# A change to a kernel

A Trainium2 kernel in Tile for eight cores. Each change is traced through the code before it is run; then its result is given, and at the end why.

## The kernel

This version passes the check below.

~~~python
import numpy as np
import concourse.bass as bass
from concourse import mybir
from concourse.masks import make_identity
F32 = mybir.dt.float32
BF = mybir.dt.bfloat16
HF = mybir.dt.float16
ACT = mybir.ActivationFunctionType
OP = mybir.AluOpType
AX = mybir.AxisListType.X
GROUPS = [list(range(8))]
H = 512
CAP = 96
NJ = CAP // 16
EC = 8 * CAP
NEG = -30000.0
def input_shard_spec():
    return {"L0_attn_x": (("core_a", "core_b"), None, None)}
def kernel(tc, ins, outs):
    nc = tc.nc
    from contextlib import ExitStack
    with ExitStack() as ctx:
        _body(tc, nc, ins, outs, ctx)
def _body(tc, nc, ins, outs, ctx):
    wp = ctx.enter_context(tc.sbuf_pool(name="wp", bufs=1))
    wk = ctx.enter_context(tc.sbuf_pool(name="wk", bufs=2))
    pp = ctx.enter_context(tc.psum_pool(name="pp", bufs=1))
    def T(shape, dt, name, tag=None):
        return wp.tile(shape, dt, name=name, tag=tag or name)
    def W(shape, dt, tag, bufs=2):
        return wk.tile(shape, dt, name=tag, tag=tag, bufs=bufs)
    def PS(shape=None, dt=F32, tag="pm"):
        return pp.tile(shape or [128, 512], dt, name=tag, tag=tag, bufs=2)
    def PF(shape=None, dt=F32):
        return PS(shape, dt, "pf")
    def PA():
        return pp.tile([128, 2, 512], F32, name="pa", tag="pa", bufs=2)
    def evac(eng, out, in_, scale=None, bias=None):
        if eng == "A":
            nc.scalar.activation(
                out=out, in_=in_, func=ACT.Identity if (bias is not None) else ACT.Copy,
                scale=1.0 if scale is None else scale, **({"bias": bias} if bias is not None else {}),
            )
        elif scale is None and bias is None:
            nc.vector.tensor_copy(out=out, in_=in_)
        elif bias is None:
            nc.vector.tensor_scalar(out=out, in0=in_, scalar1=scale, scalar2=None, op0=OP.mult)
        else:
            nc.vector.tensor_scalar(out=out, in0=in_, scalar1=scale, scalar2=bias, op0=OP.mult, op1=OP.add)
    blocks = []
    def open_block():
        blocks.append(tc.block(schedule_with_timeline_sim=True))
        blocks[-1].__enter__()
    def close_block():
        blocks.pop().__exit__(None, None, None)
    ENG = [mybir.EngineType.PE, mybir.EngineType.Activation, mybir.EngineType.DVE, mybir.EngineType.Pool, mybir.EngineType.SP]
    open_block()
    x_in = ins["L0_attn_x"]
    x_t = T([128, 4, H], BF, "x_t")
    for i in range(2):
        nc.sync.dma_start(out=x_t[:, 2 * i:2 * i + 2, :], in_=x_in[0, i * 256:(i + 1) * 256, :].rearrange("(t p) f -> p t f", p=128))
    pid_v = nc.vector.partition_id()
    ev_v = nc.s_assert_within(nc.vector.snap((pid_v // 2) * 2), 0, 6)
    half_v = nc.vector.snap(pid_v % 2)
    peer_v = nc.s_assert_within(nc.vector.snap(ev_v + 1 - half_v), 0, 7)
    own_v = nc.s_assert_within(nc.vector.snap(half_v * 256), 0, 256)
    oth_v = nc.s_assert_within(nc.vector.snap((1 - half_v) * 256), 0, 256)
    own2_v = nc.s_assert_within(nc.vector.snap(half_v * 2), 0, 2)
    pid_a = nc.scalar.partition_id()
    own2_g = nc.s_assert_within(nc.gpsimd.snap((nc.gpsimd.partition_id() % 2) * 2), 0, 2)
    pid_sp = nc.sync.partition_id()
    half_sp = nc.sync.snap(pid_sp % 2)
    own_off = nc.sync.snap(half_sp * 256)
    oth_off = nc.sync.snap((1 - half_sp) * 256)
    wqkvT = T([128, 3, 4, 256], BF, "wqkvT")
    for i, n in enumerate(("Wk", "Wq", "Wv")):
        nc.sync.dma_start_transpose(out=wqkvT[:, i], in_=ins["L0_ffn_" + n][bass.ds(own_off, 256), :])
    x_own = T([128, 2, H], BF, "x_own")
    nc.sync.dma_start(out=x_own[:], in_=x_in[0, bass.ds(own_off, 256), :].rearrange("(t p) f -> p t f", p=128))
    def behind(ld, after):
        if after is not None:
            tc.add_manual_dep(ld.ins, after.ins.name, mybir.DependencyInfo(mybir.DependencyClass.Sync, mybir.DependencyReason.DATA),
                              reason="keep the DMA queues free for the exchange")
    def load_w(name, k0, nk, cols, tag, after=None):
        t = T([128, nk, cols], BF, "w_%s_%d" % (name, k0), tag)
        behind(nc.sync.dma_start(out=t[:], in_=ins[name][k0 * 128:(k0 + nk) * 128, :].rearrange("(k p) f -> p k f", p=128)), after)
        return t
    rows = np.zeros((8, 128, 4), np.float32)
    for r in range(8):
        rows[r, :, 1] = float(r % 2)
        rows[r, :, 2] = 256.0 * (1 - r % 2)
    tab = nc.inline_tensor(rows)
    percore = T([128, 4], F32, "percore")
    hflag, decb = percore[:, 1:2], percore[:, 2:3]
    warm = T([1, 1], F32, "warm")
    nc.vector.memset(warm[:], 0.0)
    nc.scalar.activation(out=warm[:], in_=warm[:], func=ACT.Exp)
    vr1 = T([4, 128], BF, "vr1")
    nc.scalar.dma_start(out=vr1[:], in_=ins["L0_ffn_w_ln1"][:].rearrange("(c p) -> c p", p=128))
    nc.scalar.dma_start(out=percore[:], in_=tab[bass.ds(pid_a, 1), :, :].rearrange("o p f -> (o p) f"))
    def bcast_load(name, after=None):
        t = T([128, H], BF, "b_" + name)
        behind(nc.sync.dma_start(out=t[:], in_=ins[name][None, :].to_broadcast([128, H])), after)
        return t
    vec_names = ["L0_ffn_w_ln2", "L0_attn_tm_g", "L0_attn_tm_b", "L0_attn_cm_g", "L0_attn_cm_b", "L0_attn_time_first", "L0_attn_time_decay"]
    vrow = T([28, 128], BF, "vrow")
    for i, n in enumerate(vec_names):
        nc.scalar.dma_start(out=vrow[4 * i:4 * i + 4, :], in_=ins[n][:].rearrange("(c p) -> c p", p=128))
    wr_n = T([8, H], BF, "wr_n")
    nc.scalar.dma_start(out=wr_n[:], in_=ins["L0_ffn_Wr"][:, :])
    ln1g, ln1b = bcast_load("L0_attn_ln1_g"), bcast_load("L0_attn_ln1_b")
    woT = T([128, 4, H], BF, "woT")
    pe_sp = bass.ds(pid_sp, 1)
    wgT = T([128, 4, 1024], BF, "wgT")
    wuT = T([128, 4, 1024], BF, "wuT")
    wdT = T([128, 8, H], BF, "wdT")
    for i, off in enumerate((own_off, oth_off)):
        nc.sync.dma_start_transpose(out=woT[:, 2 * i:2 * i + 2, :], in_=ins["L0_ffn_Wo"][:, bass.ds(off, 256)])
    nc.sync.dma_start_transpose(out=wgT[:], in_=ins["L0_ffn_Wg"][pe_sp, :, :].rearrange("o t f -> (o t) f"))
    nc.sync.dma_start_transpose(out=wuT[:], in_=ins["L0_ffn_Wu"][pe_sp, :, :].rearrange("o t f -> (o t) f"))
    nc.sync.dma_start_transpose(out=wdT[:], in_=ins["L0_ffn_Wd"][pe_sp, :, :].rearrange("o t f -> (o t) f"))
    rwv = load_w("L0_attn_Wv", 0, 4, 512, "rwv")
    rwo = load_w("L0_attn_Wo", 0, 4, 512, "rwo")
    bo_r = T([1, H], BF, "bo_r")
    nc.sync.dma_start(out=bo_r[:], in_=ins["L0_attn_bo"][None, :])
    ident = T([128, 128], BF, "ident")
    make_identity(nc, ident[:])
    mhalf = T([128, 4], F32, "mhalf")
    nc.gpsimd.memset(mhalf[:], -0.5)
    wsrc = T([128, 512], BF, "wsrc")
    nc.vector.memset(wsrc[:], 0.0)
    def order(ld, prev):
        tc.add_manual_dep(ld.ins, prev.ins.name, mybir.DependencyInfo(mybir.DependencyClass.Sync, mybir.DependencyReason.DATA),
                          reason="engine order")
    def pe_warm(n, src, pool, prev=None):
        ps = pool()
        for i in range(n):
            m = nc.tensor.matmul(ps[:, 0:512], src[:, 0:128], src[:, 0:512], start=True, stop=True)
            if prev is not None and i == 0:
                order(m, prev)
    pe_warm(13, wsrc, PF)
    def stats(src_ap, mv_ap):
        st = W([128, 6], F32, "bnst", 4)
        nc.vector.bn_stats(out=st[:], in_=src_ap)
        nc.vector.bn_aggr(out=mv_ap, in_=st[:])
    def rstd(out, var, eps, n=1):
        t = W([128, 4], F32, "rst", 4)
        nc.gpsimd.tensor_scalar(out=t[:, 0:n], in0=var, scalar1=1.0, scalar2=eps, op0=OP.mult, op1=OP.add)
        nc.gpsimd.tensor_tensor(out=out, in0=t[:, 0:n], in1=mhalf[:, 0:n], op=OP.pow)
    I32 = mybir.dt.int32
    def rstd_v(out, var, eps, n):
        x = W([128, 2], F32, "nx", 2)
        y = W([128, 2], F32, "ny", 2)
        z = W([128, 2], F32, "nz", 2)
        x, y, z = x[:, 0:n], y[:, 0:n], z[:, 0:n]
        first = nc.vector.tensor_scalar(out=x, in0=var, scalar1=1.0, scalar2=eps, op0=OP.mult, op1=OP.add)
        nc.vector.tensor_scalar(out=z.bitcast(I32), in0=x.bitcast(I32), scalar1=1, scalar2=None, op0=OP.logical_shift_right)
        nc.vector.tensor_scalar(out=y.bitcast(I32), in0=z.bitcast(I32), scalar1=-1, scalar2=0x5F3759DF, op0=OP.mult, op1=OP.add)
        for it in range(2):
            nc.vector.scalar_tensor_tensor(out=z, in0=y, scalar=-0.5, in1=x, op0=OP.mult, op1=OP.mult)
            nc.vector.tensor_tensor(out=z, in0=z, in1=y, op=OP.mult)
            nc.vector.scalar_tensor_tensor(out=out if it else y, in0=z, scalar=1.5, in1=y, op0=OP.add, op1=OP.mult)
        return first
    mv0 = T([128, 4, 5], F32, "mv0")
    ah = T([128, 4, H], BF, "ah")
    def chain(out, var, e2, n):
        t = W([128, 4], F32, "rst", 4)
        nc.gpsimd.tensor_scalar(out=t[:, 0:n], in0=var, scalar1=1.0 + e2, scalar2=e2 * 1e-5, op0=OP.mult, op1=OP.add)
        nc.gpsimd.tensor_tensor(out=out, in0=t[:, 0:n], in1=mhalf[:, 0:n], op=OP.pow)
    for t0 in (0, 2):
        for t in (t0, t0 + 1):
            stats(x_t[:, t, :], mv0[:, t, 0:2])
        chain(mv0[:, t0:t0 + 2, 4], mv0[:, t0:t0 + 2, 1], 1e-5, 2)
    for t in range(4):
        nc.vector.tensor_scalar(out=ah[:, t, :], in0=x_t[:, t, :], scalar1=mv0[:, t, 0:1], scalar2=mv0[:, t, 4:5],
                                op0=OP.subtract, op1=OP.mult)
    rstd(mv0[:, :, 2], mv0[:, :, 1], 1e-5, 4)
    chain(mv0[:, :, 3], mv0[:, :, 1], 1e-12, 4)
    mvo = T([128, 2, 5], F32, "mvo")
    nc.gpsimd.tensor_copy(out=mvo[:], in_=mv0[:, bass.ds(own2_g, 2), :])
    m01 = T([128, 128], BF, "m01")
    nc.gpsimd.memset(m01[:], 1.0)
    nc.gpsimd.affine_select(out=m01[:], in_=m01[:], compare_op=OP.is_ge, fill=0.0, base=0, pattern=[[1, 128]], channel_multiplier=-1)
    tri = T([128, 128], BF, "tri")
    nc.gpsimd.memset(tri[:], 0.0)
    nc.gpsimd.affine_select(out=tri[:], in_=tri[:], compare_op=OP.is_ge, fill=1.0, base=0, pattern=[[-1, 128]], channel_multiplier=1)
    ones = T([128, 128], BF, "ones")
    nc.gpsimd.memset(ones[:], 1.0)
    tio = T([128, 256], F32, "tio")
    nc.gpsimd.iota(tio[:], pattern=[[-1, 256]], base=255, channel_multiplier=0, allow_small_or_imprecise_dtypes=True)
    iop = T([128, CAP, 8], BF, "iop")
    nc.gpsimd.iota(iop[:], pattern=[[1, CAP], [0, 8]], base=0, channel_multiplier=0, allow_small_or_imprecise_dtypes=True)
    ident16 = T([128, 128], HF, "ident16")
    nc.gpsimd.tensor_copy(out=ident16[:], in_=ident[:])
    ps = PS([128, 4], BF)
    nc.tensor.transpose(ps[:], vr1[:], ident[0:4, 0:4])
    w1v = T([128, 4], F32, "w1v")
    nc.vector.tensor_copy(out=w1v[:], in_=ps[:])
    pe_warm(3, wsrc, PF)
    ahT = T([128, 4, H], BF, "ahT")
    for t0 in range(0, 4, 2):
        ps = PS([128, 4, 256], BF)
        for t in range(2):
            if t0 + t:
                pe_warm(1, wsrc, PF)
            for c in range(4):
                nc.tensor.transpose(ps[:, c, t * 128:(t + 1) * 128], ah[:, t0 + t, c * 128:(c + 1) * 128], ident[:])
        for c in range(4):
            evac(("VVVA" if t0 == 0 else "VAVA")[c], ahT[:, c, t0 * 128:(t0 + 2) * 128], ps[:, c, :], scale=w1v[:, c:c + 1])
    vt_ps = PF([128, 28], BF)
    nc.tensor.transpose(vt_ps[:], vrow[:], ident[0:28, 0:28])
    vec = T([128, 7, 4], F32, "vec")
    nc.vector.tensor_copy(out=vec[:].rearrange("p a b -> p (a b)"), in_=vt_ps[:])
    w2v, tmg, tmb, cmg, cmb, tfv, tdv = [vec[:, i, :] for i in range(7)]
    omtf = T([128, 4], F32, "omtf")
    nc.gpsimd.tensor_scalar(out=omtf[:], in0=tfv, scalar1=-1.0, scalar2=1.0, op0=OP.mult, op1=OP.add)
    wo_n = T([128, 4, H], BF, "wo_n", "ah")
    for i, off in enumerate((own_off, oth_off)):
        nc.sync.dma_start(out=wo_n[:, :, i * 256:(i + 1) * 256], in_=ins["L0_ffn_Wo"][:, bass.ds(off, 256)].rearrange("(r p) f -> p r f", p=128))
    kT = T([128, 2, H], BF, "kT")
    qT = T([128, 2, H], BF, "qT")
    vv = T([128, 4, 8, 33], BF, "vv")
    nc.gpsimd.memset(vv[:, :, :, 32:33], 1.0)
    def qk_proj(c, pool):
        for m, dst in ((0, kT), (1, qT)):
            ps = pool()
            for k in range(4):
                nc.tensor.matmul(ps[:], wqkvT[:, m, k, c * 128:(c + 1) * 128], ahT[:, k, :], start=k == 0, stop=k == 3)
            evac("AV"[m], dst[:, c, :], ps[:])
    def v_proj(t0):
        ps = PF([128, 2, 256])
        for t in range(2):
            for k in range(4):
                nc.tensor.matmul(ps[:, t, :], ahT[:, k, (t0 + t) * 128:(t0 + t + 1) * 128], wqkvT[:, 2, k, :], start=k == 0, stop=k == 3)
        evac("V", vv[:, t0:t0 + 2, :, 0:32], ps[:].rearrange("p t (h d) -> p t h d", d=32))
    hN = T([128, 4, 256], BF, "hN")
    scale = 32.0 ** -0.5
    mm = nc.tensor.matmul
    SK = dict(skip_group_check=True)
    rcs = T([128, 4, 4, 2, 1], F32, "rcs")
    def attn_scores(ul, kq, qq):
        pt = {}
        for kbs in ((0,), (1, 3), (2,)):
            pa = PA()
            spans = []
            o = 0
            for kb in kbs:
                spans.append((kb, o))
                o += 512 - kb * 128
            for j in range(2):
                g = 32 * (2 * ul + j)
                for n, (kb, o0) in enumerate(spans):
                    w = 512 - kb * 128
                    mm(pa[:, j, o0:o0 + w], kq(g, kb * 128, kb * 128 + 128), qq(g, kb * 128, 512), start=n == 0,
                       stop=n == len(spans) - 1, **SK)
            p = W([128, 2, o], BF, "p%d" % kbs[0], 2)
            nc.scalar.activation(out=p[:], in_=pa[:, :, 0:o], func=ACT.Exp, scale=scale)
            for kb, o0 in spans:
                pt[kb] = (p, o0)
                nc.vector.tensor_tensor(out=p[:, :, o0:o0 + 128], in0=p[:, :, o0:o0 + 128],
                                        in1=m01[:].unsqueeze(1).to_broadcast([128, 2, 128]), op=OP.mult)
        return pt
    def attn_av(pt, vh, rc, hn):
        ou = PS([128, 4, 2, 33])
        first = True
        for j in range(2):
            for qt in range(4):
                for kb in range(qt + 1):
                    p, o0 = pt[kb]
                    a = o0 + (qt - kb) * 128
                    mm(ou[:, qt, j, :], p[:, j, a:a + 128], vh(kb, j), start=first, stop=kb == qt, **SK)
                    first = False
        nc.vector.reciprocal(out=rc, in_=ou[:, :, :, 32:33])
        nc.vector.tensor_tensor(out=hn.rearrange("p q (h d) -> p q h d", d=32),
                                in0=ou[:, :, :, 0:32], in1=rc.to_broadcast([128, 4, 2, 32]), op=OP.mult)
    def scores(u):
        c = u // 2
        return attn_scores(u % 2, lambda g, a, b: kT[g:g + 32, c, a:b], lambda g, a, b: qT[g:g + 32, c, a:b])
    def av(u, pt):
        attn_av(pt, lambda kb, j: vv[:, kb, 2 * u + j, :], rcs[:, u], hN[:, :, u * 64:(u + 1) * 64])
    kq_dram = nc.dram_tensor("kq_scratch", [2, 256, H], BF)
    hT = T([128, 4, 256], BF, "hT")
    hpay = T([128, 512], BF, "hpay")
    def heads_out():
        pss = [PS([128, H], BF) for _ in range(2)]
        for c in range(2):
            for t in range(4):
                nc.tensor.transpose(pss[c][:, t * 128:(t + 1) * 128], hN[:, t, c * 128:(c + 1) * 128], ident[:])
        for c in range(2):
            nc.vector.tensor_copy(out=hpay[:, c * 256:(c + 1) * 256], in_=pss[c][:, bass.ds(oth_v, 256)])
        for c in range(2):
            nc.vector.tensor_copy(out=hT[:, c, :], in_=pss[c][:, bass.ds(own_v, 256)])
    def exact_attention():
        maskw = T([128, 896], BF, "maskw")
        nc.gpsimd.memset(maskw[:], 0.0)
        nc.gpsimd.affine_select(out=maskw[:], in_=maskw[:], compare_op=OP.is_ge, fill=NEG, base=384, pattern=[[-1, 896]], channel_multiplier=1)
        for m, src in ((0, kT), (1, qT)):
            nc.sync.dma_start(out=kq_dram[m].rearrange("(c p) t -> p c t", p=128), in_=src[:])
        with tc.For_i(0, 8) as h:
            kqh = W([32, 2, H], BF, "p0", 2)
            nc.sync.dma_start(out=kqh[:], in_=kq_dram[:, bass.ds(h * 32, 32), :].rearrange("m p t -> p m t"))
            vh = W([128, 4, 32], BF, "tm", 2)
            nc.vector.tensor_copy(out=vh[:], in_=vv[:, :, bass.ds(h, 1), 0:32].rearrange("p k o d -> p k (o d)"))
            with tc.For_i(0, 4) as qt:
                qh = W([32, 128], BF, "aff", 2)
                nc.vector.tensor_copy(out=qh[:], in_=kqh[:, 1, bass.ds(qt * 128, 128)])
                ps = PF()
                mm(ps[:], qh[:], kqh[:, 0, :], start=True, stop=True)
                sc = W([128, H], F32, "p1", 2)
                nc.vector.tensor_tensor(out=sc[:], in0=ps[:], in1=maskw[:, bass.ds(384 - qt * 128, 512)], op=OP.add)
                st = W([128, 4], F32, "rst", 4)
                nc.vector.tensor_reduce(out=st[:, 0:1], in_=sc[:], axis=AX, op=OP.max)
                nc.vector.tensor_scalar(out=st[:, 1:2], in0=st[:, 0:1], scalar1=-scale, scalar2=None, op0=OP.mult)
                pr = W([128, H], BF, "p2", 2)
                nc.scalar.activation(out=pr[:], in_=sc[:], func=ACT.Exp, scale=scale, bias=st[:, 1:2], accum_out=st[:, 2:3])
                nc.vector.reciprocal(out=st[:, 3:4], in_=st[:, 2:3])
                ps = PF([128, H], BF)
                for kb in range(4):
                    nc.tensor.transpose(ps[:, kb * 128:(kb + 1) * 128], pr[:, kb * 128:(kb + 1) * 128], ident[:])
                prT = W([128, H], BF, "p2", 2)
                nc.vector.tensor_copy(out=prT[:], in_=ps[:])
                ps = PS([128, 32])
                for kb in range(4):
                    mm(ps[:], prT[:, kb * 128:(kb + 1) * 128], vh[:, kb, :], start=kb == 0, stop=kb == 3)
                nc.vector.tensor_scalar(out=hN[:, bass.ds(qt, 1), bass.ds(h * 32, 32)].rearrange("p o d -> p (o d)"), in0=ps[:],
                                        scalar1=st[:, 3:4], scalar2=None, op0=OP.mult)
    qk_proj(0, PS)
    pts = [scores(0)]
    v_proj(0)
    v_proj(2)
    qk_proj(1, PF)
    for u in range(1, 4):
        pts.append(scores(u))
        av(u - 1, pts[u - 1])
    av(3, pts[3])
    okc = T([128, 32], F32, "okc")
    okd = T([128, 32], F32, "okd")
    cnt = T([128, 1], F32, "cnt")
    cntb = T([128, 1], BF, "cntb")
    flag = T([1, 1], mybir.dt.int32, "flag")
    rcf = rcs[:].rearrange("p a b c d -> p (a b c d)")
    nc.vector.tensor_scalar(out=okc[:], in0=rcf, scalar1=1e-30, scalar2=None, op0=OP.is_ge)
    nc.vector.scalar_tensor_tensor(out=okd[:], in0=rcf, scalar=1e30, in1=okc[:], op0=OP.is_le, op1=OP.mult, accum_out=cnt[:])
    nc.vector.tensor_copy(out=cntb[:], in_=cnt[:])
    ps = PS([1, 1])
    nc.tensor.matmul(ps[:], cntb[:], ones[:, 0:1], start=True, stop=True)
    nc.vector.tensor_copy(out=flag[:], in_=ps[:])
    heads_out()
    wrT = T([128, 4, 8], HF, "wrT")
    ps = PF([128, 4, 8], BF)
    for k in range(4):
        nc.tensor.transpose(ps[:, k, :], wr_n[:, k * 128:(k + 1) * 128], ident[0:8, 0:8])
    for k in range(4):
        evac("V", wrT[:, k, :], ps[:, k, :], scale=w2v[:, k:k + 1])
    def affine_ln(src, mean, rs, g, b, dst):
        t = W([128, H], HF, "aff", 2)
        nc.gpsimd.tensor_scalar(out=t[:], in0=src, scalar1=mean, scalar2=rs, op0=OP.subtract, op1=OP.mult)
        nc.vector.tensor_tensor(out=t[:], in0=t[:], in1=g[:], op=OP.mult)
        nc.vector.tensor_tensor(out=t[:], in0=t[:], in1=b[:], op=OP.add)
        mv = W([128, 2], F32, "affmv", 2)
        stats(t[:], mv[:])
        rr = W([128, 1], F32, "affr", 2)
        rstd(rr[:], mv[:, 1:2], 1e-12)
        nc.vector.tensor_scalar(out=dst, in0=t[:], scalar1=mv[:, 0:1], scalar2=rr[:], op0=OP.subtract, op1=OP.mult)
    def to_chan(src, dst, g, b, engs):
        for c in range(4):
            ps = PF([128, 256], HF)
            for t in range(2):
                nc.tensor.transpose(ps[:, t * 128:(t + 1) * 128], src[:, t, c * 128:(c + 1) * 128], ident16[:])
            evac(engs[c], dst[:, c, 1:257], ps[:], scale=g[:, c:c + 1], bias=b[:, c:c + 1])
    xlh = T([128, 2, H], HF, "xlh")
    for t in range(2):
        affine_ln(x_own[:, t, :], mvo[:, t, 0:1], mvo[:, t, 3:4], ln1g, ln1b, xlh[:, t, :])
    xn = T([128, 2, H], HF, "xn")
    for t in range(2):
        nc.gpsimd.tensor_scalar(out=xn[:, t, :], in0=x_own[:, t, :], scalar1=mvo[:, t, 0:1], scalar2=mvo[:, t, 2:3],
                                op0=OP.subtract, op1=OP.mult)
    xlT = T([128, 4, 257], HF, "xlT")
    to_chan(xlh, xlT, tmg, tmb, "VVVV")
    okv = nc.values_load(flag[0:1, 0:1], engines=ENG, min_val=0, max_val=4096)
    close_block()
    with tc.If(okv < 4096, preferred_fallthrough_block=False):
        exact_attention()
        heads_out()
    open_block()
    hrec = T([128, 8, 512], BF, "hrec")
    with tc.collective(replica_groups=GROUPS, shared_outs=[hrec[:]], sems=1, stream="moe") as cc:
        inc = cc.remote_dma_broadcast_einops(hrec[:], hpay[:],
                                             remote_sem=cc.sems[0], repeat="R p f -> S p R f")
        cc.wait_inc(cc.sems[0], inc, acquire=[hrec[:]])
    w2h = T([128, 4, 8], HF, "w2h")
    ps = PF([128, 4, 8])
    for c in range(4):
        for k in range(4):
            nc.tensor.matmul(ps[:, c, :], wo_n[:, k, c * 128:(c + 1) * 128], wrT[:, k, :], start=k == 0, stop=k == 3)
    nc.vector.tensor_copy(out=w2h[:], in_=ps[:])
    xnT = T([128, 4, 256], HF, "xnT")
    for c0 in range(0, 4, 2):
        ps = PF([128, 2, 256], HF)
        for c in range(2):
            for t in range(2):
                nc.tensor.transpose(ps[:, c, t * 128:(t + 1) * 128], xn[:, t, (c0 + c) * 128:(c0 + c + 1) * 128], ident16[:])
        evac("V", xnT[:, c0:c0 + 2, :], ps[:])
    decbias = T([128, 4], F32, "decbias")
    nc.vector.tensor_scalar(out=decbias[:], in0=tdv, scalar1=decb, scalar2=None, op0=OP.mult)
    dec = T([128, 4, 256], HF, "dec")
    for c in range(4):
        nc.scalar.activation(out=dec[:, c, :], in_=tio[:], func=ACT.Exp, scale=tdv[:, c:c + 1], bias=decbias[:, c:c + 1])
    pay1 = T([128, 8], F32, "pay1")
    def rwv_proj(c, prev=None):
        ps = PF([128, 256])
        for k in range(4):
            m = nc.tensor.matmul(ps[:], rwv[:, k, c * 128:(c + 1) * 128], xlT[:, k, 1:257], start=k == 0, stop=k == 3)
            if prev is not None and k == 0:
                order(m, prev)
        jk = W([128, 256], F32, "jk", 1)
        nc.vector.scalar_tensor_tensor(out=jk[:], in0=ps[:], scalar=1.0, in1=dec[:, c, :], op0=OP.mult, op1=OP.mult,
                                       accum_out=pay1[:, c:c + 1])
    rwv_proj(0)
    rwv_proj(1)
    mixT = T([128, 4, 256], HF, "mixT")
    for c in range(4):
        tm = W([128, 256], HF, "tm", 2)
        nc.vector.tensor_scalar(out=tm[:, 1:256], in0=xlT[:, c, 1:256], scalar1=omtf[:, c:c + 1], scalar2=None, op0=OP.mult)
        nc.vector.scalar_tensor_tensor(out=mixT[:, c, 1:256], in0=xlT[:, c, 2:257], scalar=tfv[:, c:c + 1], in1=tm[:, 1:256], op0=OP.mult, op1=OP.add)
    h_arrived = nc.vector.tensor_copy(out=hT[:, 2:4, :], in_=hrec[:, bass.ds(peer_v, 1), :].rearrange("p o (c t) -> p (o c) t", c=2))
    ssq = T([128, 2], F32, "ssq")
    r2 = T([128, 2], F32, "r2")
    xr = T([128, 2, H], BF, "xr")
    lg = PF([128, 2, 8])
    for t in range(2):
        for k in range(4):
            nc.tensor.matmul(lg[:, t, :], xnT[:, k, t * 128:(t + 1) * 128], wrT[:, k, :], start=t + k == 0, stop=False, **SK)
    for k in range(4):
        for t in range(2):
            nc.tensor.matmul(lg[:, t, :], hT[:, k, t * 128:(t + 1) * 128], w2h[:, k, :], start=False, stop=k == 3, **SK)
    lgs = T([128, 2, 8], F32, "lgs")
    nc.vector.tensor_copy(out=lgs[:], in_=lg[:])
    xps = []
    for t in range(2):
        ps = PS()
        xps.append(ps)
        nc.tensor.matmul(ps[:], ident16[:], xn[:, t, :], start=True, stop=False)
        for k in range(4):
            nc.tensor.matmul(ps[:], hT[:, k, t * 128:(t + 1) * 128], woT[:, k, :], start=False, stop=k == 3)
        junk = W([128, H], BF, "p2", 2)
        nc.scalar.activation(out=junk[:], in_=ps[:], func=ACT.Square, accum_out=ssq[:, t:t + 1])
    t2s = T([128, 2], F32, "t2s")
    nc.gpsimd.tensor_scalar(out=t2s[:], in0=ssq[:], scalar1=1.0 / H, scalar2=1e-5, op0=OP.mult, op1=OP.add)
    nc.gpsimd.tensor_tensor(out=r2[:], in0=t2s[:], in1=mhalf[:, 0:2], op=OP.pow)
    for t in range(2):
        evac("VA"[t], xr[:, t, :], xps[t][:], scale=r2[:, t:t + 1])
    top = T([128, 2, 8], F32, "top")
    for t in range(2):
        nc.vector.max(out=top[:, t, :], in_=lgs[:, t, :])
    mask = T([128, 2, 8], BF, "mask")
    cw = T([128, 2, 8], F32, "cw")
    ntop = T([128, 2], F32, "ntop")
    den = T([128, 2], F32, "den")
    nc.vector.tensor_tensor(out=mask[:], in0=lgs[:], in1=top[:, :, 1:2].to_broadcast([128, 2, 8]), op=OP.is_ge)
    posp = PF([128, 2, 8])
    nc.tensor.matmul(posp[:, 0, :], tri[:], mask[:, 0, :], start=True, stop=True)
    nc.tensor.matmul(posp[:, 1, :], tri[:], mask[:, 1, :], start=True, stop=False)
    pos_last = nc.tensor.matmul(posp[:, 1, :], ones[:], mask[:, 0, :], start=False, stop=True)
    posm = T([128, 2, 8], F32, "posm")
    nc.vector.tensor_scalar(out=posm[:], in0=mask[:], scalar1=-1000.0, scalar2=1000.0, op0=OP.mult, op1=OP.add)
    nc.vector.tensor_tensor(out=posm[:], in0=posm[:], in1=posp[:], op=OP.add)
    posb = T([128, 2, 8], BF, "posb")
    nc.vector.tensor_copy(out=posb[:], in_=posm[:])
    dsp = T([128, 2, CAP, 8], BF, "dsp")
    for t in range(2):
        dsp_last = nc.vector.tensor_tensor(out=dsp[:, t], in0=iop[:], in1=posb[:, t, :].unsqueeze(1).to_broadcast([128, CAP, 8]), op=OP.is_equal)
    rwv_proj(2, pos_last)
    rwv_proj(3, pos_last)
    nc.vector.tensor_copy(out=pay1[:, 4:8], in_=xlT[:, :, 256])
    rec1 = T([128, 8, 8], F32, "rec1")
    with tc.collective(replica_groups=GROUPS, shared_outs=[rec1[:]], sems=1, stream="rwkv") as cc:
        inc = cc.remote_dma_broadcast_einops(rec1[:], pay1[:], remote_sem=cc.sems[0], repeat="R p f -> S p R f")
        cc.wait_inc(cc.sems[0], inc, acquire=[rec1[:]])
    pair1 = T([128, 2, 8], F32, "pair1")
    p1_arrived = nc.vector.tensor_copy(out=pair1[:], in_=rec1[:, bass.ds(ev_v, 2), :])
    rwr = load_w("L0_attn_Wr", 0, 4, 512, "rwr", p1_arrived)
    pe_warm(6, junk, lambda: PA()[:, 0, :], pos_last)
    xs = T([128, 8, 4, CAP], BF, "xs")
    xe = T([128, 8, 4, CAP], BF, "xe")
    hc = CAP // 2
    for k in range(4):
        pa = PA() if k < 2 else None
        for s in range(2):
            ps = pa[:, s, 0:8 * hc] if k < 2 else (PF if k == 2 else PS)([128, 8 * hc])[:]
            for t in range(2):
                dis_last = nc.tensor.matmul(ps, xr[:, t, k * 128:(k + 1) * 128], dsp[:, t, s * hc:(s + 1) * hc, :], start=t == 0, stop=t == 1)
            evac("VA"[(k + s) % 2], xs[:, :, k, s * hc:(s + 1) * hc], ps.rearrange("p (i e) -> p e i", e=8), scale=w2v[:, k:k + 1])
    with tc.collective(replica_groups=GROUPS, shared_outs=[xe[:]], sems=1, stream="moe") as cc:
        inc = cc.remote_dma_broadcast_einops(xe[:].rearrange("p s k i -> p s (k i)"), xs[:].rearrange("p s k i -> p s (k i)"),
                                             remote_sem=cc.sems[0], rearrange="R p S f -> S p R f")
        cc.wait_inc(cc.sems[0], inc, acquire=[xe[:]])
    ovf = T([128, 2, 8], F32, "ovf")
    ocn = T([128, 1], F32, "ocn")
    ocb = T([128, 1], BF, "ocb")
    oflag = T([1, 1], mybir.dt.int32, "oflag")
    nc.vector.tensor_scalar(out=ovf[:], in0=posm[:], scalar1=CAP - 0.5, scalar2=None, op0=OP.is_ge)
    nc.vector.scalar_tensor_tensor(out=ovf[:], in0=posm[:], scalar=500.0, in1=ovf[:], op0=OP.is_le, op1=OP.mult, accum_out=ocn[:])
    nc.vector.tensor_copy(out=ocb[:], in_=ocn[:])
    ps = PS([1, 1])
    ov_last = nc.tensor.matmul(ps[:], ocb[:], ones[:, 0:1], start=True, stop=True)
    nc.vector.tensor_copy(out=oflag[:], in_=ps[:])
    vmx = T([128, 4], F32, "vmx")
    nc.vector.tensor_tensor(out=vmx[:], in0=pair1[:, 0, 0:4], in1=pair1[:, 1, 0:4], op=OP.add)
    vmb = T([128, 4, 128], BF, "vmb")
    nc.vector.tensor_copy(out=vmb[:], in_=vmx[:].unsqueeze(2).to_broadcast([128, 4, 128]))
    nc.vector.tensor_scalar(out=xlT[:, :, 0], in0=pair1[:, 0, 4:8], scalar1=hflag, scalar2=None, op0=OP.mult)
    tm0 = T([128, 4], F32, "tm0")
    tm1 = T([128, 4], F32, "tm1")
    nc.vector.tensor_tensor(out=tm0[:], in0=xlT[:, :, 0], in1=omtf[:], op=OP.mult)
    nc.vector.tensor_tensor(out=tm1[:], in0=xlT[:, :, 1], in1=tfv, op=OP.mult)
    nc.vector.tensor_tensor(out=mixT[:, :, 0], in0=tm0[:], in1=tm1[:], op=OP.add)
    ups = PF()
    for k in range(4):
        m = nc.tensor.matmul(ups[:], vmb[:, k, :], rwo[:, k, :], start=k == 0, stop=False)
        if k == 0:
            order(m, dis_last)
    nc.tensor.matmul(ups[:], ones[0:1, :], bo_r[:], start=False, stop=True)
    uh = T([128, H], HF, "uh")
    evac("A", uh[:], ups[:], scale=0.5)
    x2 = T([128, 2, H], HF, "x2")
    xch = T([128, 2, H], HF, "xch", "kT")
    mvx = T([128, 2, 2], F32, "mvx")
    mvy = T([128, 2, 2], F32, "mvy")
    rsx = T([128, 2], F32, "rsx")
    rsy = T([128, 2], F32, "rsy")
    affx = T([128, 2, H], HF, "affx", "xlh2")
    for t in range(2):
        ps = PF()
        for k in range(4):
            nc.tensor.matmul(ps[:], mixT[:, k, t * 128:(t + 1) * 128], rwr[:, k, :], start=k == 0, stop=k == 3)
        th = W([128, H], BF, "th", 2)
        nc.scalar.activation(out=th[:], in_=ps[:], func=ACT.Tanh, scale=0.5)
        tmp = W([128, H], HF, "tmpx", 2)
        nc.vector.scalar_tensor_tensor(out=tmp[:], in0=th[:], scalar=1.0, in1=uh[:], op0=OP.add, op1=OP.mult)
        nc.vector.tensor_tensor(out=x2[:, t, :], in0=tmp[:], in1=xn[:, t, :], op=OP.add)
        stats(x2[:, t, :], mvx[:, t, :])
    base = T([128, 2, H], F32, "base")
    for t in range(2):
        order(nc.vector.tensor_tensor(out=base[:, t, :], in0=xps[t][:], in1=x_own[:, t, :], op=OP.add), dsp_last)
    nc.vector.scalar_tensor_tensor(out=ntop[:], in0=top[:, :, 0], scalar=-1.0, in1=r2[:], op0=OP.mult, op1=OP.mult)
    for t in range(2):
        nc.scalar.activation(out=cw[:, t, :], in_=lgs[:, t, :], func=ACT.Exp, scale=r2[:, t:t + 1], bias=ntop[:, t:t + 1])
    nc.vector.tensor_tensor(out=cw[:], in0=cw[:], in1=mask[:], op=OP.mult)
    nc.vector.tensor_reduce(out=den[:], in_=cw[:], axis=AX, op=OP.add)
    nc.vector.reciprocal(out=den[:], in_=den[:])
    nc.vector.tensor_tensor(out=cw[:], in0=cw[:], in1=den[:].unsqueeze(2).to_broadcast([128, 2, 8]), op=OP.mult)
    nc.vector.tensor_tensor(out=ovf[:], in0=ovf[:], in1=cw[:], op=OP.mult)
    ov = nc.values_load(oflag[0:1, 0:1], engines=ENG, min_val=0, max_val=4096)
    close_block()
    with tc.If(ov > 0, preferred_fallthrough_block=False):
        xrT = T([128, 4, 256], BF, "xrT", "qT")
        for c0 in range(0, 4, 2):
            ps = PS([128, 2, 256], BF)
            for c in range(2):
                for t in range(2):
                    nc.tensor.transpose(ps[:, c, t * 128:(t + 1) * 128], xr[:, t, (c0 + c) * 128:(c0 + c + 1) * 128], ident[:])
            evac("V", xrT[:, c0:c0 + 2, :], ps[:])
        wgf, wuf = ins["L0_ffn_Wg"], ins["L0_ffn_Wu"]
        with tc.For_i(0, 8) as e:
            with tc.For_i(0, 8) as ic:
                gu = W([128, 2, H], BF, "p0", 2)
                dn = W([128, 4, 128], BF, "p2", 2)
                nc.sync.dma_start(out=gu[:, 0, :], in_=wgf[bass.ds(e, 1), bass.ds(ic * 128, 128), :].rearrange("o p f -> p (o f)"))
                nc.sync.dma_start(out=gu[:, 1, :], in_=wuf[bass.ds(e, 1), bass.ds(ic * 128, 128), :].rearrange("o p f -> p (o f)"))
                nc.sync.dma_start(out=dn[:], in_=ins["L0_ffn_Wd"][bass.ds(e, 1), :, bass.ds(ic * 128, 128)].rearrange("o (t p) f -> p (o t) f", p=128))
                ps = PF([128, 4, 256], BF)
                for k in range(4):
                    for m in range(2):
                        nc.tensor.transpose(ps[:, k, m * 128:(m + 1) * 128], gu[:, m, k * 128:(k + 1) * 128], ident[:])
                guT = W([128, 4, 256], BF, "p1", 2)
                for k in range(4):
                    evac("V", guT[:, k, :], ps[:, k, :], scale=w2v[:, k:k + 1])
                ps = PF([128, H], BF)
                for k in range(4):
                    nc.tensor.transpose(ps[:, k * 128:(k + 1) * 128], dn[:, k, :], ident[:])
                dnT = W([128, H], BF, "th", 2)
                evac("V", dnT[:], ps[:])
                for t in range(2):
                    ps = PS([128, 256])
                    for k in range(4):
                        nc.tensor.matmul(ps[:], xrT[:, k, t * 128:(t + 1) * 128], guT[:, k, :], start=k == 0, stop=k == 3)
                    sg = W([128, 128], BF, "aff", 2)
                    nc.scalar.activation(out=sg[:], in_=ps[:, 0:128], func=ACT.Silu)
                    av = W([128, 128], BF, "tm", 2)
                    nc.vector.tensor_tensor(out=av[:], in0=ps[:, 128:256], in1=sg[:], op=OP.mult)
                    ps = PF([128, 128], BF)
                    nc.tensor.transpose(ps[:], av[:], ident[:])
                    aT = W([128, 128], BF, "fin", 4)
                    evac("V", aT[:], ps[:])
                    ps = PS()
                    nc.tensor.matmul(ps[:], aT[:], dnT[:], start=True, stop=True)
                    nc.vector.scalar_tensor_tensor(out=base[:, t, :], in0=ps[:], scalar=ovf[:, t, bass.ds(e, 1)], in1=base[:, t, :], op0=OP.mult, op1=OP.add)
    open_block()
    xe_arrived = nc.gpsimd.tensor_copy(out=warm[:], in_=xe[0:1, 0, 0, 0:1])
    ln2g, ln2b = bcast_load("L0_attn_ln2_g", xe_arrived), bcast_load("L0_attn_ln2_b", xe_arrived)
    wck = [load_w("L0_attn_Wck", 0, 2, 2048, "wck0", xe_arrived)]
    wck.append(load_w("L0_attn_Wck", 2, 2, 2048, "wck1", xe_arrived))
    wcr = load_w("L0_attn_Wcr", 0, 4, 512, "wcr", xe_arrived)
    wcv = [load_w("L0_attn_Wcv", 4 * i, 4, 512, ("wcv0", "wcv1", "ahT", "ah")[i], xe_arrived) for i in range(4)]
    actT = [T([128, 4, EC], BF, "actT0", "wqkvT"), T([128, 4, EC], BF, "actT1")]
    HN = EC // 2
    def expert_up(it):
        hg = PA()
        hu = PA()
        for (dst, w) in ((hg, wgT), (hu, wuT)):
            for k in range(4):
                for s in range(2):
                    up = nc.tensor.matmul(dst[:, s, 0:HN], w[:, k, it * 128:(it + 1) * 128], xe[:, :, k, :].rearrange("p r (j i) -> p j r i", i=16)[:, s * (NJ // 2):(s + 1) * (NJ // 2)],
                                     start=k == 0, stop=k == 3)
        sg = W([128, 2, HN], BF, "p1", 2)
        nc.scalar.activation(out=sg[:], in_=hg[:, :, 0:HN], func=ACT.Silu)
        return up, nc.vector.tensor_tensor(out=actT[it // 4][:, it % 4, :].rearrange("p (s n) -> p s n", s=2), in0=hu[:, :, 0:HN], in1=sg[:], op=OP.mult)
    def aff2(t, prev):
        a = affx[:, t, :]
        order(nc.vector.tensor_scalar(out=a, in0=x2[:, t, :], scalar1=mvx[:, t, 0:1], scalar2=rsx[:, t:t + 1], op0=OP.subtract, op1=OP.mult), prev)
        nc.vector.tensor_tensor(out=a, in0=a, in1=ln2g[:], op=OP.mult)
        nc.vector.tensor_tensor(out=a, in0=a, in1=ln2b[:], op=OP.add)
        stats(a, mvy[:, t, :])
    e0 = expert_up(0)
    e1 = expert_up(1)
    order(rstd_v(rsx[:], mvx[:, :, 1], 1e-12, 2), e1[1])
    e2 = expert_up(2)
    aff2(0, e2[1])
    e3 = expert_up(3)
    aff2(1, e3[1])
    e4 = expert_up(4)
    order(rstd_v(rsy[:], mvy[:, :, 1], 1e-12, 2), e4[1])
    for t in range(2):
        nc.vector.tensor_scalar(out=xch[:, t, :], in0=affx[:, t, :], scalar1=mvy[:, t, 0:1], scalar2=rsy[:, t:t + 1], op0=OP.subtract, op1=OP.mult)
        nc.gpsimd.tensor_tensor(out=base[:, t, :], in0=base[:, t, :], in1=x2[:, t, :], op=OP.add)
    xcT = T([128, 4, 257], HF, "xcT")
    to_chan(xch, xcT, cmg, cmb, "VAVA")
    pay2 = T([128, 4], HF, "pay2")
    nc.vector.tensor_copy(out=pay2[:], in_=xcT[:, :, 256])
    rec2 = T([128, 8, 4], HF, "rec2")
    with tc.collective(replica_groups=GROUPS, shared_outs=[rec2[:]], sems=1, stream="rwkv") as cc:
        inc = cc.remote_dma_broadcast_einops(rec2[:], pay2[:], remote_sem=cc.sems[0], repeat="R p f -> S p R f")
        cc.wait_inc(cc.sems[0], inc, acquire=[rec2[:]])
    nc.vector.tensor_scalar(out=xcT[:, :, 0], in0=rec2[:, bass.ds(ev_v, 1), :].rearrange("p o f -> p (o f)"),
                            scalar1=hflag, scalar2=None, op0=OP.mult)
    e5 = expert_up(5)
    e6 = expert_up(6)
    e7 = expert_up(7)
    cwT = T([128, 2, NJ, 128], BF, "cwT")
    for t in range(2):
        dw = W([128, NJ, 8, 16], BF, "dw", 1)
        dwi = nc.vector.tensor_tensor(out=dw[:].rearrange("p j e i -> p j i e"), in0=dsp[:, t].rearrange("p (j i) e -> p j i e", i=16),
                                in1=cw[:, t, :].unsqueeze(1).unsqueeze(1).to_broadcast([128, NJ, 16, 8]), op=OP.mult)
        order(dwi, e7[1])
        ps = PF([128, NJ, 128], BF)
        for j in range(NJ):
            nc.tensor.transpose(ps[:, j, :], dw[:, j].rearrange("p e i -> p (e i)"), ident[:])
        evac("V", cwT[:, t], ps[:])
    out = outs[0]
    yr = []
    ys = T([128, 2, NJ, 256], BF, "ys", "xs")
    for n in range(2):
        y = T([128, NJ, 256], BF, "yr%d" % n)
        for j in range(NJ):
            ps = PS([128, 256])
            for it in range(8):
                nc.tensor.matmul(ps[:], actT[it // 4][:, it % 4, j * 128:(j + 1) * 128], wdT[:, it, n * 256:(n + 1) * 256], start=it == 0, stop=it == 7)
            evac("A" if j % 2 else "V", ys[:, n, j, :], ps[:])
        with tc.collective(replica_groups=GROUPS, shared_outs=[y[:]], sems=1, stream="moe") as cc:
            inc = cc.remote_dma_broadcast_einops(y[:].rearrange("p j f -> p (j f)"), ys[:, n].rearrange("p j f -> p (j f)"),
                                                 remote_sem=cc.sems[0], rearrange="R (S i) f -> S (R i) f")
            cc.wait_inc(cc.sems[0], inc, acquire=[y[:]])
        yr.append(y)
    kcT = T([128, 16, 256], BF, "kcT", "hrec")
    for f0 in range(0, 16, 2):
        ps = PF([128, 2, 256])
        for f in range(2):
            for k in range(4):
                nc.tensor.matmul(ps[:, f, :], wck[k // 2][:, k % 2, (f0 + f) * 128:(f0 + f + 1) * 128], xcT[:, k, 0:256],
                                 start=k == 0, stop=k == 3)
        kr = W([128, 2, 256], BF, "kr", 2)
        nc.scalar.activation(out=kr[:], in_=ps[:], func=ACT.Relu)
        nc.vector.tensor_tensor(out=kcT[:, f0:f0 + 2, :], in0=kr[:], in1=kr[:], op=OP.mult)
    for n in range(2):
        for t in range(2):
            fs = slice(n * 256, (n + 1) * 256)
            ps = PF([128, 2, 256])
            for k in range(4):
                nc.tensor.matmul(ps[:, 0, :], xcT[:, k, 1 + t * 128:129 + t * 128], wcr[:, k, fs], start=k == 0, stop=k == 3)
            th = W([128, 256], BF, "th2", 2)
            nc.scalar.activation(out=th[:], in_=ps[:, 0, :], func=ACT.Tanh, scale=0.5)
            for f in range(16):
                vc_last = nc.tensor.matmul(ps[:, 1, :], kcT[:, f, t * 128:(t + 1) * 128], wcv[f // 4][:, f % 4, fs], start=f == 0, stop=f == 15)
            rv = W([128, 256], F32, "p0", 2)
            nc.vector.scalar_tensor_tensor(out=rv[:], in0=th[:], scalar=1.0, in1=ps[:, 1, :], op0=OP.add, op1=OP.mult)
            nc.vector.scalar_tensor_tensor(out=base[:, t, fs], in0=rv[:], scalar=0.5, in1=base[:, t, fs], op0=OP.mult, op1=OP.add)
            pn = 2 * t + n
            ps = PS([128, 256])
            for j in range(NJ):
                m = nc.tensor.matmul(ps[:], cwT[:, t, j, :], yr[n][:, j, :], start=j == 0, stop=j == NJ - 1)
                if j == 0:
                    order(m, vc_last)
            fin = W([128, 256], BF, "fin", 4)
            nc.vector.tensor_tensor(out=fin[:], in0=ps[:], in1=base[:, t, fs], op=OP.add)
            every = T([128, 8, 256], BF, "every%d" % pn, ("woT", "x_t", "rwv", "woT")[pn])
            with tc.collective(replica_groups=GROUPS, shared_outs=[every[:]], sems=1, stream="moe") as cc:
                inc = cc.remote_dma_broadcast_einops(every[:], fin[:], remote_sem=cc.sems[0], repeat="R p f -> S p R f")
                cc.wait_inc(cc.sems[0], inc, acquire=[every[:]])
            for b in range(4):
                nc.sync.dma_start(out=out[b, :, fs].rearrange("(r t p) f -> t p r f", t=2, p=128)[t], in_=every[:, 2 * b:2 * b + 2, :])
    close_block()
~~~

## The check

Each version is built for the chip and then run in the instruction-level simulator with its race detector on. The run must end, and the outputs must be finite and agree with the reference within bounds. A version can fail by a data race, a semaphore race, a deadlock, NaN or inf, wrong values, a read of memory that it has not written, or a refusal by the build. The simulator fills memory that was never written with NaN and refuses most reads of bytes that still belong to an earlier tile. Tile gives a tile its slot at its first write; tiles of one tag take their slots in the order in which the code first writes them, while other ready work may be reordered; a deadlock over slots is found when the kernel is built.

## Change 1, to the kernel above

~~~diff
--- before.py
+++ after.py
@@ -37,16 +37,15 @@
         return pp.tile([128, 2, 512], F32, name="pa", tag="pa", bufs=2)
     def evac(eng, out, in_, scale=None, bias=None):
         if eng == "A":
-            nc.scalar.activation(
+            return nc.scalar.activation(
                 out=out, in_=in_, func=ACT.Identity if (bias is not None) else ACT.Copy,
                 scale=1.0 if scale is None else scale, **({"bias": bias} if bias is not None else {}),
             )
-        elif scale is None and bias is None:
-            nc.vector.tensor_copy(out=out, in_=in_)
-        elif bias is None:
-            nc.vector.tensor_scalar(out=out, in0=in_, scalar1=scale, scalar2=None, op0=OP.mult)
-        else:
-            nc.vector.tensor_scalar(out=out, in0=in_, scalar1=scale, scalar2=bias, op0=OP.mult, op1=OP.add)
+        if scale is None and bias is None:
+            return nc.vector.tensor_copy(out=out, in_=in_)
+        if bias is None:
+            return nc.vector.tensor_scalar(out=out, in0=in_, scalar1=scale, scalar2=None, op0=OP.mult)
+        return nc.vector.tensor_scalar(out=out, in0=in_, scalar1=scale, scalar2=bias, op0=OP.mult, op1=OP.add)
     blocks = []
     def open_block():
         blocks.append(tc.block(schedule_with_timeline_sim=True))
@@ -407,15 +406,17 @@
     for c in range(4):
         nc.scalar.activation(out=dec[:, c, :], in_=tio[:], func=ACT.Exp, scale=tdv[:, c:c + 1], bias=decbias[:, c:c + 1])
     pay1 = T([128, 8], F32, "pay1")
-    def rwv_proj(c, prev=None):
+    def rwv_proj(c, prev=None, vprev=None):
         ps = PF([128, 256])
         for k in range(4):
             m = nc.tensor.matmul(ps[:], rwv[:, k, c * 128:(c + 1) * 128], xlT[:, k, 1:257], start=k == 0, stop=k == 3)
             if prev is not None and k == 0:
                 order(m, prev)
         jk = W([128, 256], F32, "jk", 1)
-        nc.vector.scalar_tensor_tensor(out=jk[:], in0=ps[:], scalar=1.0, in1=dec[:, c, :], op0=OP.mult, op1=OP.mult,
+        j = nc.vector.scalar_tensor_tensor(out=jk[:], in0=ps[:], scalar=1.0, in1=dec[:, c, :], op0=OP.mult, op1=OP.mult,
                                        accum_out=pay1[:, c:c + 1])
+        if vprev is not None:
+            order(j, vprev)
     rwv_proj(0)
     rwv_proj(1)
     mixT = T([128, 4, 256], HF, "mixT")
@@ -424,6 +425,7 @@
         nc.vector.tensor_scalar(out=tm[:, 1:256], in0=xlT[:, c, 1:256], scalar1=omtf[:, c:c + 1], scalar2=None, op0=OP.mult)
         nc.vector.scalar_tensor_tensor(out=mixT[:, c, 1:256], in0=xlT[:, c, 2:257], scalar=tfv[:, c:c + 1], in1=tm[:, 1:256], op0=OP.mult, op1=OP.add)
     h_arrived = nc.vector.tensor_copy(out=hT[:, 2:4, :], in_=hrec[:, bass.ds(peer_v, 1), :].rearrange("p o (c t) -> p (o c) t", c=2))
+    rwr = load_w("L0_attn_Wr", 0, 4, 512, "rwr", h_arrived)
     ssq = T([128, 2], F32, "ssq")
     r2 = T([128, 2], F32, "r2")
     xr = T([128, 2, H], BF, "xr")
@@ -449,7 +451,7 @@
     nc.gpsimd.tensor_scalar(out=t2s[:], in0=ssq[:], scalar1=1.0 / H, scalar2=1e-5, op0=OP.mult, op1=OP.add)
     nc.gpsimd.tensor_tensor(out=r2[:], in0=t2s[:], in1=mhalf[:, 0:2], op=OP.pow)
     for t in range(2):
-        evac("VA"[t], xr[:, t, :], xps[t][:], scale=r2[:, t:t + 1])
+        xr_evac = evac("AV"[t], xr[:, t, :], xps[t][:], scale=r2[:, t:t + 1])
     top = T([128, 2, 8], F32, "top")
     for t in range(2):
         nc.vector.max(out=top[:, t, :], in_=lgs[:, t, :])
@@ -470,8 +472,8 @@
     dsp = T([128, 2, CAP, 8], BF, "dsp")
     for t in range(2):
         dsp_last = nc.vector.tensor_tensor(out=dsp[:, t], in0=iop[:], in1=posb[:, t, :].unsqueeze(1).to_broadcast([128, CAP, 8]), op=OP.is_equal)
-    rwv_proj(2, pos_last)
-    rwv_proj(3, pos_last)
+    rwv_proj(2, pos_last, xr_evac)
+    rwv_proj(3, pos_last, xr_evac)
     nc.vector.tensor_copy(out=pay1[:, 4:8], in_=xlT[:, :, 256])
     rec1 = T([128, 8, 8], F32, "rec1")
     with tc.collective(replica_groups=GROUPS, shared_outs=[rec1[:]], sems=1, stream="rwkv") as cc:
@@ -479,7 +481,6 @@
         cc.wait_inc(cc.sems[0], inc, acquire=[rec1[:]])
     pair1 = T([128, 2, 8], F32, "pair1")
     p1_arrived = nc.vector.tensor_copy(out=pair1[:], in_=rec1[:, bass.ds(ev_v, 2), :])
-    rwr = load_w("L0_attn_Wr", 0, 4, 512, "rwr", p1_arrived)
     pe_warm(6, junk, lambda: PA()[:, 0, :], pos_last)
     xs = T([128, 8, 4, CAP], BF, "xs")
     xe = T([128, 8, 4, CAP], BF, "xe")
@@ -490,7 +491,7 @@
             ps = pa[:, s, 0:8 * hc] if k < 2 else (PF if k == 2 else PS)([128, 8 * hc])[:]
             for t in range(2):
                 dis_last = nc.tensor.matmul(ps, xr[:, t, k * 128:(k + 1) * 128], dsp[:, t, s * hc:(s + 1) * hc, :], start=t == 0, stop=t == 1)
-            evac("VA"[(k + s) % 2], xs[:, :, k, s * hc:(s + 1) * hc], ps.rearrange("p (i e) -> p e i", e=8), scale=w2v[:, k:k + 1])
+            xs_evac = evac("VA"[(k + s) % 2], xs[:, :, k, s * hc:(s + 1) * hc], ps.rearrange("p (i e) -> p e i", e=8), scale=w2v[:, k:k + 1])
     with tc.collective(replica_groups=GROUPS, shared_outs=[xe[:]], sems=1, stream="moe") as cc:
         inc = cc.remote_dma_broadcast_einops(xe[:].rearrange("p s k i -> p s (k i)"), xs[:].rearrange("p s k i -> p s (k i)"),
                                              remote_sem=cc.sems[0], rearrange="R p S f -> S p R f")
@@ -542,7 +543,7 @@
         stats(x2[:, t, :], mvx[:, t, :])
     base = T([128, 2, H], F32, "base")
     for t in range(2):
-        order(nc.vector.tensor_tensor(out=base[:, t, :], in0=xps[t][:], in1=x_own[:, t, :], op=OP.add), dsp_last)
+        order(nc.vector.tensor_tensor(out=base[:, t, :], in0=xps[t][:], in1=x_own[:, t, :], op=OP.add), xs_evac)
     nc.vector.scalar_tensor_tensor(out=ntop[:], in0=top[:, :, 0], scalar=-1.0, in1=r2[:], op0=OP.mult, op1=OP.mult)
     for t in range(2):
         nc.scalar.activation(out=cw[:, t, :], in_=lgs[:, t, :], func=ACT.Exp, scale=r2[:, t:t + 1], bias=ntop[:, t:t + 1])
@@ -647,6 +648,20 @@
     e5 = expert_up(5)
     e6 = expert_up(6)
     e7 = expert_up(7)
+    th2 = []
+    def rc_proj(n):
+        ps = PF([128, 2, 256])
+        for t in range(2):
+            for k in range(4):
+                m = nc.tensor.matmul(ps[:, t, :], xcT[:, k, 1 + t * 128:129 + t * 128], wcr[:, k, n * 256:(n + 1) * 256], start=k == 0, stop=k == 3)
+                if t + k == 0:
+                    first = m
+        th = W([128, 2, 256], BF, "th2", 2)
+        nc.scalar.activation(out=th[:], in_=ps[:], func=ACT.Tanh, scale=0.5)
+        th2.append(th)
+        return first, m
+    rc0 = rc_proj(0)
+    order(rc0[0], e7[0])
     cwT = T([128, 2, NJ, 128], BF, "cwT")
     for t in range(2):
         dw = W([128, NJ, 8, 16], BF, "dw", 1)
@@ -662,11 +677,14 @@
     ys = T([128, 2, NJ, 256], BF, "ys", "xs")
     for n in range(2):
         y = T([128, NJ, 256], BF, "yr%d" % n)
-        for j in range(NJ):
-            ps = PS([128, 256])
-            for it in range(8):
-                nc.tensor.matmul(ps[:], actT[it // 4][:, it % 4, j * 128:(j + 1) * 128], wdT[:, it, n * 256:(n + 1) * 256], start=it == 0, stop=it == 7)
-            evac("A" if j % 2 else "V", ys[:, n, j, :], ps[:])
+        for j0 in range(0, NJ, 2):
+            ps = PA()
+            for j in range(2):
+                for it in range(8):
+                    m = nc.tensor.matmul(ps[:, j, 0:256], actT[it // 4][:, it % 4, (j0 + j) * 128:(j0 + j + 1) * 128], wdT[:, it, n * 256:(n + 1) * 256], start=it == 0, stop=it == 7)
+                    if n + j0 + j + it == 0:
+                        order(m, rc0[1])
+            evac("A", ys[:, n, j0:j0 + 2, :], ps[:, :, 0:256])
         with tc.collective(replica_groups=GROUPS, shared_outs=[y[:]], sems=1, stream="moe") as cc:
             inc = cc.remote_dma_broadcast_einops(y[:].rearrange("p j f -> p (j f)"), ys[:, n].rearrange("p j f -> p (j f)"),
                                                  remote_sem=cc.sems[0], rearrange="R (S i) f -> S (R i) f")
@@ -682,18 +700,17 @@
         kr = W([128, 2, 256], BF, "kr", 2)
         nc.scalar.activation(out=kr[:], in_=ps[:], func=ACT.Relu)
         nc.vector.tensor_tensor(out=kcT[:, f0:f0 + 2, :], in0=kr[:], in1=kr[:], op=OP.mult)
+    rc1 = rc_proj(1)
     for n in range(2):
         for t in range(2):
             fs = slice(n * 256, (n + 1) * 256)
-            ps = PF([128, 2, 256])
-            for k in range(4):
-                nc.tensor.matmul(ps[:, 0, :], xcT[:, k, 1 + t * 128:129 + t * 128], wcr[:, k, fs], start=k == 0, stop=k == 3)
-            th = W([128, 256], BF, "th2", 2)
-            nc.scalar.activation(out=th[:], in_=ps[:, 0, :], func=ACT.Tanh, scale=0.5)
+            ps = PF([128, 256])
             for f in range(16):
-                vc_last = nc.tensor.matmul(ps[:, 1, :], kcT[:, f, t * 128:(t + 1) * 128], wcv[f // 4][:, f % 4, fs], start=f == 0, stop=f == 15)
+                vc_last = nc.tensor.matmul(ps[:], kcT[:, f, t * 128:(t + 1) * 128], wcv[f // 4][:, f % 4, fs], start=f == 0, stop=f == 15)
+                if n + t + f == 0:
+                    order(vc_last, rc1[1])
             rv = W([128, 256], F32, "p0", 2)
-            nc.vector.scalar_tensor_tensor(out=rv[:], in0=th[:], scalar=1.0, in1=ps[:, 1, :], op0=OP.add, op1=OP.mult)
+            nc.vector.scalar_tensor_tensor(out=rv[:], in0=th2[n][:, t, :], scalar=1.0, in1=ps[:], op0=OP.add, op1=OP.mult)
             nc.vector.scalar_tensor_tensor(out=base[:, t, fs], in0=rv[:], scalar=0.5, in1=base[:, t, fs], op0=OP.mult, op1=OP.add)
             pn = 2 * t + n
             ps = PS([128, 256])
~~~

### Trace

1. Hunks in order.
 - `evac` now returns its instruction; operands and engine choice are unchanged.
 - `rwv_proj` gains `vprev`, an order edge on the `jk` multiply (tag "jk", `pay1`).
 - The `rwr` load (tag "rwr") moves up, behind `h_arrived`.
 - The `xr` evacuations change from "VA" to "AV" and are named `xr_evac`; `rwv_proj(2)` and `rwv_proj(3)` wait on it.
 - The old `rwr` line is removed.
 - The `xs` evacuations are named `xs_evac`.
 - `base` is ordered behind `xs_evac` instead of `dsp_last`; this touches `xps` in tag "pm".
 - `rc_proj` is new: one PF tile and a [128,2,256] tile in tag "th2".
 - The down projection uses PA pairs and evacuates on ScalarE.
 - `rc1` comes before the last loop, whose PF tile becomes [128,256].

2. `evac`. The "A" branch returns, so the following `if` lines are reached only for "V". All four forms issue the same instruction as before. Closed.

3. The `rwr` load. Who reads it, and is the tag shared? `rwr` is written only by this load and read by the `mixT` matmuls. `h_arrived` is assigned on the line directly above. `h_arrived` reads `hrec` and writes `hT[:, 2:4, :]`, and neither needs `rwr`. No cycle forms, and the read has a tracked producer.

4. `xr` and `vprev`. At t=0 the engine is A and at t=1 it is V, so `xr_evac` ends as the VectorE instruction for t=1. It needs `xps[1]` and `r2`. `r2` comes from `ssq`, which comes from the two Square activations. Could any of these wait on `rwv_proj(2)`? That projection takes a PF slot after `lg` and `posp`. `lg` is freed by `lgs`, and `posp` by the `posm` add. Neither freeing passes through `jk`, and `xps` is in "pm". The chain runs one way, so there is no cycle here. `xr_evac` covers only t=1, but the edge is for ordering alone; the dispatch matmuls' reads of `xr[:, 0]` are tracked as data.

5. `base` behind `xs_evac`. First, which instruction is `xs_evac`? The loops run k=0..3 and s=0..1, and the name is overwritten each time. The first trip is k=0, s=0: engine "VA"[0]=V, tile PA. In the middle, k=2 uses PF tiles. The last trip is k=3, s=1: "VA"[4%2]=V. Its tile comes from `(PF if k == 2 else PS)([128, 8 * hc])`, so it is a PS tile in tag "pm". k=3 therefore takes two "pm" tiles, s=0 then s=1.

6. Who holds "pm" at that time? `PS` gives `bufs=2`. Before the dispatch, `for t in range(2): ps = PS(); xps.append(ps)` first-writes `xps[0]` and `xps[1]`. No `PS()` lies between them and k=3:
 - `posp` and `rwv_proj` use PF.
 - `pe_warm(6, ...)` uses `PA()[:, 0, :]`.
 - k=0 and k=1 use PA, and k=2 uses PF.

 So once both `xps` tiles are written, the two slots hold `xps[0]` and `xps[1]`. The next first write in the tag is k=3, s=0.

7. When does an `xps` slot become free? Its accessors are the matmuls, the Square activation, the `xr` evacuation, and `order(nc.vector.tensor_tensor(out=base[:, t, :], in0=xps[t][:], ...), xs_evac)`. A release depends on every accessor, so the slot is held until the `base` add has read it. The add stands later in the code than k=3. Under the old edge to `dsp_last` it could be scheduled ahead of k=3, because `dsp_last` needs only `iop` and `posb` and no "pm" slot.

8. With the new edge, following the waits gives:
 - The k=3, s=0 matmul needs a "pm" slot and waits on the release of `xps[0]` or `xps[1]`.
 - That release waits on a `base` add.
 - Both `base` adds wait on `xs_evac`, the evacuation at k=3, s=1.
 - That evacuation reads the s=1 PS tile. The s=1 tile's first write needs a free slot too and comes after the s=0 tile's first write in the tag.
 
 The loop is closed.

9. Can anything open it? Is the edge perhaps in the other direction? `order(ld, prev)` passes `ld.ins` and `prev.ins.name`, the same shape as `behind`, where a load is held behind an arrival. The first argument is the one that waits. Could k=3 take the slots before `xps`? No: first writes in a tag follow code order, and `xs_evac` also needs `xr`, which is computed from `xps`. Could another bank serve? The tags fill PSUM: "pm" 2 + "pf" 2 + "pa" 2×2 = 8 banks, and a tag has only its own slots. The k=3 tile is 8×48=384 fp32, which is 1536 bytes, one bank in "pm". The cycle stays on every schedule.

10. `rc_proj`. The tile is 2×256 fp32 = 2048 bytes, one bank. The group for t=0 ends (k=3) before t=1 starts, so the bits cleared by `start` at t=1 affect no open sum. `th2[0]` and `th2[1]` use the two slots of tag "th2" and no third tile is made. It reads `xcT` columns 1..256, which `to_chan` wrote. `rc0[0]` waits on `e7[0]`, the last up matmul, and this does not point backwards.

11. Down projection. `ps[:, j, 0:256]` puts j=0 and j=1 in separate banks of one PA tile. NJ=6 gives j0=0,2,4, covering j 0..5. The evacuation shape is [128,2,256] on both sides, and ScalarE may read PSUM. The order on the first matmul behind `rc0[1]` is forward only.

12. Last loop. The edge on f=0 goes to `rc1[1]`, whose PF tile is freed by its Tanh. `th2[n][:, t, :]` is [128,256] and matches `ps`. These places show no second fault.

13. Weighing. The only fault found is the slot cycle in "pm": k=3 dispatch tiles, `xps` release, `base` adds, `xs_evac`. It depends on no timing, and slot deadlocks are found while the kernel is built, before any value could be wrong. The forecast is a deadlock reported at build.

Verdict before the run: it deadlocks (chance of passing: 3 in 100).

### Result

The version deadlocked.

~~~text
concourse.bass_interp.DeadlockException: Deadlock detected!
Tile pm_872 (needed by I-873, InstMatmult from kernel.py::493) is waiting for a slot of tag 'pm' (without tag= or offset=, a tile's tag is its name) of pool 'pp' (bufs=2); all of that tag's slots are held by pm_777, pm_785.
If the tiles on a line above must be live at the same time, raise bufs= for their tag or give some of them another tag.
Core 0, ins I-874, InstMatmult from kernel.py::493 deadlocked waiting for instruction I-873, InstMatmult from kernel.py::493 to start in instruction I-874
Core 0, ins I-875, InstActivation from kernel.py::40 deadlocked waiting for instruction I-874, InstMatmult from kernel.py::493 to complete in instruction I-875
Core 0, ins I-877, InstMatmult from kernel.py::493 deadlocked waiting for instruction I-873, InstMatmult from kernel.py::493 to start in instruction I-877
Core 0, ins I-879, InstTensorScalarPtr from kernel.py::47 deadlocked waiting for instruction I-878, InstMatmult from kernel.py::493 to complete in instruction I-879
Core 0, ins I-879, InstTensorScalarPtr from kernel.py::47 deadlocked waiting for instruction I-873, InstMatmult from kernel.py::493 to start in instruction I-879
Core 0, ins I-882, InstRemoteDMABroadcastHostgenTriggerAnt from kernel.py::496 deadlocked waiting for instruction I-875, InstActivation from kernel.py::40 to complete in instruction I-882
Core 0, ins I-882, InstRemoteDMABroadcastHostgenTriggerAnt from kernel.py::496 deadlocked waiting for instruction I-879, InstTensorScalarPtr from kernel.py::47 to complete in instruction I-882
Core 0, ins I-883, InstRemoteWaitInc from kernel.py::498 deadl
~~~

## Why change 1 failed

Another version passed the same check. Against the failing version:

~~~diff
--- before.py
+++ after.py
@@ -452,6 +452,7 @@
     nc.gpsimd.tensor_tensor(out=r2[:], in0=t2s[:], in1=mhalf[:, 0:2], op=OP.pow)
     for t in range(2):
         xr_evac = evac("AV"[t], xr[:, t, :], xps[t][:], scale=r2[:, t:t + 1])
+    base = T([128, 2, H], F32, "base")
     top = T([128, 2, 8], F32, "top")
     for t in range(2):
         nc.vector.max(out=top[:, t, :], in_=lgs[:, t, :])
@@ -482,6 +483,8 @@
     pair1 = T([128, 2, 8], F32, "pair1")
     p1_arrived = nc.vector.tensor_copy(out=pair1[:], in_=rec1[:, bass.ds(ev_v, 2), :])
     pe_warm(6, junk, lambda: PA()[:, 0, :], pos_last)
+    for t in range(2):
+        evac("A", base[:, t, :], xps[t][:])
     xs = T([128, 8, 4, CAP], BF, "xs")
     xe = T([128, 8, 4, CAP], BF, "xe")
     hc = CAP // 2
@@ -541,9 +544,8 @@
         nc.vector.scalar_tensor_tensor(out=tmp[:], in0=th[:], scalar=1.0, in1=uh[:], op0=OP.add, op1=OP.mult)
         nc.vector.tensor_tensor(out=x2[:, t, :], in0=tmp[:], in1=xn[:, t, :], op=OP.add)
         stats(x2[:, t, :], mvx[:, t, :])
-    base = T([128, 2, H], F32, "base")
-    for t in range(2):
-        order(nc.vector.tensor_tensor(out=base[:, t, :], in0=xps[t][:], in1=x_own[:, t, :], op=OP.add), xs_evac)
+    for t in range(2):
+        nc.gpsimd.tensor_tensor(out=base[:, t, :], in0=base[:, t, :], in1=x_own[:, t, :], op=OP.add)
     nc.vector.scalar_tensor_tensor(out=ntop[:], in0=top[:, :, 0], scalar=-1.0, in1=r2[:], op0=OP.mult, op1=OP.mult)
     for t in range(2):
         nc.scalar.activation(out=cw[:, t, :], in_=lgs[:, t, :], func=ACT.Exp, scale=r2[:, t:t + 1], bias=ntop[:, t:t + 1])
~~~

The changed line `order(nc.vector.tensor_tensor(out=base[:, t, :], in0=xps[t][:], ...), xs_evac)` makes both last reads of the `xps` tiles wait for the last dispatch evacuation. `xs_evac` ends as the instruction of k=3, s=1, whose tile comes from `(PF if k == 2 else PS)([128, 8 * hc])`, tag "pm", `bufs=2`. Both "pm" slots are held by `xps[0]` and `xps[1]`, most likely the message's pm_777 and pm_785; the needed pm_872 is then the k=3, s=0 tile. Its first matmul I-873 waits for a slot, a slot waits for a `base` add, and each add waits for `xs_evac`, which waits for the s=1 tile behind I-873. The rule, stated by the message, is that a tag has only its `bufs` slots and a new tile waits until one is released. In the passing kernel the edge went to `dsp_last`, which needs no "pm" slot.

The repair cures it. `evac("A", base[:, t, :], xps[t][:])` is written before the dispatch loop with no edge to `xs_evac`, so it empties `xps` first. `nc.gpsimd.tensor_tensor` then adds `x_own` from SBUF, and the ordered add is gone.

On a chip. The build stops while the instructions are being ordered, so no program exists and nothing reaches a chip.

The trace in hindsight. The forecast was right. Steps 5 to 8 decided it: `xs_evac` ends at k=3, s=1 in "pm", both slots are held by `xps`, and the release waits on `xs_evac`; the message names the same tag, `bufs=2` and two holders. Recounted: 8 banks in all, 384 fp32 = 1536 bytes for the k=3 tile. Step 9's doubt about the direction of `order` rested on its likeness to `behind`; the result fits that reading. The passing version keeps the `rc_proj`, PA pair and moved `rwr` lines, so steps 3, 10, 11 and 12 are borne out in the simulator.

To carry over. When an order edge on the last reader of a PSUM tile is moved to a later instruction, list the tiles that instruction needs: if one takes its first write in the same tag while all its slots are held by the tiles being read, the edge closes a cycle.
